# A change to a kernel

A Trainium2 kernel in Tile for eight cores. Each change is traced through the code before it is run; then its result is given, and at the end why.

## The inputs

From the reference program:

~~~python
kernel_name = 'mk_adaln_d1_jaxref_r4_297c4b'
~~~

The reference program's inputs, by name, type and shape, before any split over the cores:

~~~text
L0_attn_hidden_states: bfloat16 [2, 2048, 256]
L0_attn_ln_gamma: bfloat16 [256]
L0_attn_ln_beta: bfloat16 [256]
L0_attn_W_qkv: bfloat16 [768, 256]
L0_attn_b_qkv: bfloat16 [768]
L0_attn_W_out: bfloat16 [256, 256]
L0_attn_b_out: bfloat16 [256]
L0_ffn_gate_w: bfloat16 [8, 256]
L0_ffn_gate_b: bfloat16 [8]
L0_ffn_w1: bfloat16 [8, 256, 256]
L0_ffn_b1: bfloat16 [8, 256]
L0_ffn_w2: bfloat16 [8, 256, 256]
L0_ffn_b2: bfloat16 [8, 256]
L0_ffn_w3: bfloat16 [8, 256, 256]
L0_ffn_b3: bfloat16 [8, 256]
L0_c: bfloat16 [2, 256]
L0_wmod: bfloat16 [256, 1536]
~~~

## The kernel

This version passes the check below.

~~~python
import numpy as np
import concourse.bass as bass
import concourse.tile as tile
from concourse import mybir
from concourse.libnrt import (
    PhysicalAddress,
    get_dma_mask_from_physical,
    logical_to_physical_core_id,
)
from concourse.masks import make_identity
F32 = mybir.dt.float32
BF = mybir.dt.bfloat16
U32 = mybir.dt.uint32
ALU = mybir.AluOpType
ACTF = mybir.ActivationFunctionType
ET = mybir.EngineType
EPS = 1e-5
VW = 17
SLOT = 512 + 2 * 16 * VW
BLOCKS = [(0, 0, 128), (1, 0, 128), (2, 0, 128), (3, 0, 128)]
HALF, POS = (0, 0, 1, 1), (0, 1, 0, 1)
KEYS = [(0, 0), (0, 1), (0, 2), (0, 3)]
KEYS += [(d, t) for x in (0, 2) for d in (1, 2, 3) for t in (x, x + 1)]
RATE = 0.9
def input_shard_spec():
    return {
        "L0_attn_hidden_states": ("core_a", ("core_b", "hbm"), None),
        "L0_c": ("core_a", None),
    }
def _phys(arm, r):
    chip = arm.logical - arm.logical % 8
    return logical_to_physical_core_id(chip + r, arm.node_id_4, trn_type="TRN2")
def _engines(mask, n, taken=0):
    mine = [e for e in range(16) if (mask & ~taken) >> e & 1][:n]
    assert len(mine) == n
    return sum(1 << e for e in mine)
def kernel(tc, ins, outs):
    nc = tc.nc
    V, S, P, T = nc.vector, nc.scalar, nc.gpsimd, nc.tensor
    g = lambda n: ins["L0_" + n]
    x_d, c_d, wmod_d = g("attn_hidden_states"), g("c"), g("wmod")
    out_d = outs[0]
    nb = len(BLOCKS)
    with (
        tc.sbuf_pool(name="sb", bufs=1) as sb,
        tc.sbuf_pool(name="wk", bufs=2) as wk,
        tc.psum_pool(name="ps", bufs=1) as ps,
    ):
        rot = [6, 7]
        def bank(k, shape, dt=F32, name="bk"):
            return ps.tile(shape, dt, offset=2048 * k, name=name)
        def otile(shape, dt=F32):
            rot.append(rot.pop(0))
            return bank(rot[-1], shape, dt, "o")
        res = sb.tile([128, 4, 256], BF, name="res")
        gbuf = sb.tile([128, 4, 8, 256], BF, name="gbuf")
        rslow = sb.tile([128, 4, 256], BF, name="rslow")
        gslow = sb.tile([128, 4, 8, 256], BF, name="gslow")
        rall = sb.tile([128, 4, 17], F32, name="rall")
        flag = sb.tile([128, 2], BF, name="flag")
        gflag = sb.tile([128, 8, 2], BF, name="gflag")
        ok = sb.tile([1, 1], mybir.dt.int32, name="ok")
        cc = sb.tile([128, 2], BF, name="cc")
        nc.scalar.dma_start(out=cc[:], in_=c_d[0].rearrange("(c p) -> p c", p=128))
        xt = sb.tile([128, 4, 256], BF, name="xt")
        xv = x_d[0].rearrange("(t p) f -> p t f", p=128)
        nc.sync.dma_start(out=xt[:, 0:2], in_=xv[:, 0:2])
        wm = sb.tile([128, 2, 512], BF, name="wm")
        wm2 = sb.tile([128, 2, 1024], BF, name="wm2")
        wmv = wmod_d[:, :].rearrange("(c p) n -> p c n", p=128)
        nc.sync.dma_start(out=wm[:], in_=wmv[:, :, 0:512])
        wqkv = sb.tile([128, 6, 256], BF, name="wqkv")
        wqv = g("attn_W_qkv")[:, :].rearrange("(n p) f -> p n f", p=128)
        nc.sync.dma_start(out=wqkv[:, 0:4], in_=wqv[:, 0:4])
        pcol = sb.tile([128, 10], BF, name="pcol")
        nc.sync.dma_start(out=pcol[:, 0:2], in_=g("attn_ln_gamma")[:].rearrange("(c p) -> p c", p=128))
        nc.sync.dma_start(out=xt[:, 2:4], in_=xv[:, 2:4])
        nc.sync.dma_start(out=wqkv[:, 4:6], in_=wqv[:, 4:6])
        nc.sync.dma_start(out=pcol[:, 2:4], in_=g("attn_ln_beta")[:].rearrange("(c p) -> p c", p=128))
        nc.sync.dma_start(out=pcol[:, 4:10], in_=g("attn_b_qkv")[:].rearrange("(c p) -> p c", p=128))
        tab = np.zeros((128, 14), np.float32)
        par = (np.arange(128) // 16) % 2
        tab[:, 0] = 0.25 * (par == 0)
        tab[:, 1] = 0.25 * (par == 1)
        tab[:, 2:10] = np.arange(8)
        for r in range(4):
            tab[32 * r : 32 * r + 32, 10 + r] = 1.0
        tab_d = nc.inline_tensor(tab)
        ct = sb.tile([128, 14], F32, name="ct")
        nc.sync.dma_start(ct[:], tab_d[:])
        nc.sync.dma_start(out=wm2[:], in_=wmv[:, :, 512:1536])
        wo = sb.tile([128, 2, 256], BF, name="wo")
        nc.sync.dma_start(out=wo[:], in_=g("attn_W_out")[:, :].rearrange("(n p) f -> p n f", p=128))
        rows = sb.tile([24, 256], BF, name="rows")
        nc.sync.dma_start(out=rows[0:8, :], in_=g("ffn_gate_w")[:, :])
        nc.sync.dma_start(out=rows[8:16, :], in_=g("ffn_b1")[:, :])
        nc.sync.dma_start(out=rows[16:24, :], in_=g("ffn_b2")[:, :])
        bo = sb.tile([128, 256], BF, name="bo")
        nc.sync.dma_start(out=bo[:], in_=g("attn_b_out")[:].partition_broadcast(128))
        gateb = sb.tile([128, 8], BF, name="gateb")
        nc.sync.dma_start(out=gateb[:], in_=g("ffn_gate_b")[:].partition_broadcast(128))
        b3 = sb.tile([8, 256], BF, name="b3")
        nc.sync.dma_start(out=b3[:], in_=g("ffn_b3")[:, :])
        w1 = sb.tile([128, 8, 2, 256], BF, name="w1")
        w2 = sb.tile([128, 8, 2, 256], BF, name="w2")
        w3 = sb.tile([128, 8, 2, 256], BF, name="w3")
        order = tc.manual_schedule(engines={ET.PE, ET.Activation, ET.DVE, ET.Pool})
        order.__enter__()
        zeros = sb.tile([128, 512], BF, name="zeros")
        P.memset(zeros[:], 0.0)
        warm = sb.tile([128, 1], F32, name="warm")
        V.memset(warm[:], 0.0)
        S.activation(warm[:], warm[:], ACTF.Exp)
        negsel = sb.tile([128, 16], F32, name="negsel")
        nhalf = sb.tile([128, 4], F32, name="nhalf")
        V.memset(nhalf[:], -0.5)
        idb = sb.tile([128, 128], BF, name="idb")
        make_identity(nc, idb[:])
        kvs = [[sb.tile([128, SLOT], BF, name=f"kv{d}{x}") for x in "ab"] for d in range(4)]
        def vslot(t):
            return t[:, 512:SLOT].rearrange("p (t h e) -> p t h e", t=2, h=16)
        for x in range(2):
            P.memset(vslot(kvs[0][x])[:, :, :, 16:17], 1.0)
        idf = sb.tile([128, 128], F32, name="idf")
        make_identity(nc, idf[:])
        def rstd(dst, var, sl=slice(0, 128)):
            n = dst.shape[1]
            P.tensor_scalar(dst, var, EPS, None, op0=ALU.add)
            P.tensor_tensor(dst, dst, nhalf[sl, 0:n], op=ALU.pow)
        mv = sb.tile([128, 4, 2], F32, name="mv")
        rs = sb.tile([128, 4], F32, name="rs")
        def ln_stats(dst_mv, src):
            st = wk.tile([128, 6], F32, name="st", bufs=4)
            V.bn_stats(out=st[:], in_=src)
            V.bn_aggr(out=dst_mv, in_=st[:])
        def xhat(t, dst):
            nm = sb.tile([128, 1], F32, name=f"nm{t}")
            P.tensor_scalar(nm[:], mv[:, t, 0:1], rs[:, t : t + 1], -1.0, op0=ALU.mult, op1=ALU.mult)
            S.activation(dst, xt[:, t, :], ACTF.Identity, bias=nm[:], scale=rs[:, t : t + 1])
        ln_stats(mv[:, 0, :], xt[:, 0, :])
        rstd(rs[:, 0:1], mv[:, 0:1, 1])
        ex = sb.tile([128, 2], F32, name="ex")
        S.activation(ex[:], cc[:], ACTF.Exp, scale=-1.0)
        V.tensor_scalar(ex[:], ex[:], 1.0, None, op0=ALU.add)
        V.reciprocal(ex[:], ex[:])
        sbc = sb.tile([128, 2, 2, 128], BF, name="sbc")
        V.tensor_tensor(sbc[:, 0], ex[:].unsqueeze(2).to_broadcast([128, 2, 128]),
                        cc[:].unsqueeze(2).to_broadcast([128, 2, 128]), op=ALU.mult)
        shi = sbc[:, 0, :, 0]
        ln_stats(mv[:, 1, :], xt[:, 1, :])
        rstd(rs[:, 1:2], mv[:, 1:2, 1])
        sa = sb.tile([128, 256], F32, name="sa")
        c1 = sb.tile([128, 256], F32, name="c1")
        pms = [bank(6, [128, 256], name="pm"), bank(7, [128, 256], name="pm")]
        for half in (1, 0):
            for k in range(2):
                T.matmul(pms[half][:], lhsT=sbc[:, 0, k, :], rhs=wm[:, k, half * 256 : half * 256 + 256], start=k == 0, stop=k == 1)
        V.tensor_scalar(c1[:], pms[1][:], 1.0, None, op0=ALU.add)
        S.copy(sa[:], pms[0][:])
        n1 = sb.tile([128, 256], F32, name="n1")
        n3 = sb.tile([128, 256], F32, name="n3")
        xhat(1, n1[:])
        wT = sb.tile([128, 2, 768], BF, name="wT")
        wTr = sb.tile([128, 2, 512], BF, name="wTr")
        pw = [bank(c, [128, 768], BF, "pw") for c in range(2)]
        for ns in ((0, 1, 2, 3), (4, 5)):
            for c in range(2):
                for n in ns:
                    T.transpose(pw[c][:, n * 128 : n * 128 + 128], wqkv[:, n, c * 128 : c * 128 + 128], idb[:])
        colsa = sb.tile([128, 10], F32, name="colsa")
        def weights():
            V.tensor_copy(colsa[:, 0:2], pcol[:, 0:2])
            for c in range(2):
                S.activation(wT[:, c, :], pw[c][:], ACTF.Copy, scale=colsa[:, c : c + 1])
        def raw():
            V.tensor_copy(colsa[:, 2:10], pcol[:, 2:10])
            for c in range(2):
                S.copy(wTr[:, c, 0:256], pw[c][:, 0:256])
        h = sb.tile([128, 4, 256], F32, name="h")
        ys = sb.tile([128, 4, 256], BF, name="ys")
        xnT = sb.tile([128, 2, 4, 128], BF, name="xnT")
        qp = sb.tile([128, 2, 4, 2, 128], BF, name="qp")
        qz = [sb.tile([128, 4, 2, 2, 128], BF, name=f"qz{t}") for t in range(4)]
        bqc = sb.tile([128, 2], F32, name="bqc")
        mv2s, rs2s = {}, {}
        tmps = {}
        def stats_a(t):
            tmps[t] = tmp = wk.tile([128, 256], F32, name="tmp")
            V.scalar_tensor_tensor(tmp[:], xt[:, t, :], mv[:, t, 0:1], c1[:], op0=ALU.subtract, op1=ALU.mult)
        def stats(t):
            V.scalar_tensor_tensor(h[:, t, :], tmps[t][:], rs[:, t : t + 1], sa[:], op0=ALU.mult, op1=ALU.add)
        def stats2(t, between=None):
            mv2s[t] = mv2 = wk.tile([128, 2], F32, name="mv2", bufs=4)
            rs2s[t] = rs2 = wk.tile([128, 1], F32, name="rs2", bufs=4)
            st = wk.tile([128, 6], F32, name="st", bufs=4)
            V.bn_stats(out=st[:], in_=h[:, t, :])
            if between is not None:
                between()
            V.bn_aggr(out=mv2[:], in_=st[:])
            V.tensor_scalar(rs2[:], mv2[:, 1:2], EPS, None, op0=ALU.add)
            P.tensor_tensor(rs2[:], rs2[:], nhalf[:, 0:1], op=ALU.pow)
        def norm2(t):
            V.tensor_scalar(ys[:, t, :], h[:, t, :], mv2s[t][:, 0:1], rs2s[t][:], op0=ALU.subtract, op1=ALU.mult)
        turned = {}
        def turn(t):
            turned[t] = pt = bank(2 if t == 0 else 7, [128, 256], BF, "pt")
            for c in range(2):
                T.transpose(pt[:, c * 128 : c * 128 + 128], ys[:, t, c * 128 : c * 128 + 128], idb[:])
        def x_evac(t):
            V.tensor_copy(xnT[:, :, t, :], turned[t][:].rearrange("p (c q) -> p c q", c=2))
        def q_mm(t, pq):
            for n in range(2):
                for c in range(2):
                    T.matmul(pq[:, n * 128 : n * 128 + 128], lhsT=wT[:, c, n * 128 : n * 128 + 128],
                             rhs=xnT[:, c, t, :], start=c == 0, stop=c == 1)
        def q_evac(t, pq):
            for n in range(2):
                V.scalar_tensor_tensor(
                    qp[:, n, t], pq[:, n * 128 : n * 128 + 128].unsqueeze(1).to_broadcast([128, 2, 128]),
                    bqc[:, n : n + 1], ct[:, 0:2].unsqueeze(2).to_broadcast([128, 2, 128]),
                    op0=ALU.add, op1=ALU.mult)
        pkvs = {}
        def proj(t):
            if t == 0:
                pkvs["q"] = pq = bank(4, [128, 256], name="pq")
                q_mm(0, pq[:])
            pk = bank(3 if t == 0 else 5, [128, 256], name="pk")[:]
            pv = bank(5 if t == 0 else 6, [128, 256], name="pv")[:]
            pkvs[t] = pk, pv
            for n in range(2):
                for c in range(2):
                    T.matmul(pk[:, n * 128 : n * 128 + 128], lhsT=wT[:, c, 256 + n * 128 : 384 + n * 128],
                             rhs=xnT[:, c, t, :], start=c == 0, stop=c == 1)
        def proj_v(t):
            pv = pkvs[t][1]
            for c in range(2):
                T.matmul(pv, lhsT=xnT[:, c, t, :], rhs=wT[:, c, 512:768], start=c == 0, stop=c == 1)
        def k_evac(t):
            (S.copy if t == 0 else V.tensor_copy)(kvs[0][HALF[t]][:, 0:512].rearrange("p (n q) -> p n q", n=2)[:, :, POS[t] * 128 : POS[t] * 128 + 128],
                          pkvs[t][0].rearrange("p (n q) -> p n q", n=2))
        def v_evac(t):
            (S.copy if t < 1 else V.tensor_copy)(
                vslot(kvs[0][HALF[t]])[:, POS[t], :, 0:16], pkvs[t][1].rearrange("p (h d) -> p h d", h=16))
        cctx = tc.collective(replica_groups=[list(range(8))], shared_outs=[k[:] for ks in kvs[1:] for k in ks] + [gbuf[:], gslow[:], gflag[:]], sems=9 + nb)
        cx = cctx.__enter__()
        def send(x):
            for arm in tc.SwitchCoreId([ET.Pool]):
                me = arm.logical % 8
                taken = 0
                for d in range(1, 4):
                    ph = _phys(arm, me ^ d)
                    m = _engines(get_dma_mask_from_physical(arm.pa.phys, ph), 5, taken)
                    taken |= m
                    pa = PhysicalAddress.from_phys(ph)
                    cx.remote_dma_fused([bass.RemoteDMATransfer(
                        dma_engine_mask=m, srcs=[kvs[0][x][:]],
                        dsts=[bass.Dst(kvs[d][x][:], rid=pa.rid, pnc=pa.pnc, write_sem=cx.sems[3 * x + d - 1].sem)])])
            for d in range(3):
                cx.wait_inc(cx.sems[3 * x + d], 5, acquire=[kvs[d + 1][x][:]])
        def slot(kt):
            d, t = KEYS[kt]
            return kvs[d][HALF[t]][:]
        def kpos(kt):
            return POS[KEYS[kt][1]]
        def kslot(n, kt):
            o = n * 256 + kpos(kt) * 128
            return slot(kt)[:, o : o + 128]
        cols = sb.tile([128, 2, 24], F32, name="cols")
        ga = sb.tile([128, 256], F32, name="ga")
        gb = sb.tile([128, 256], F32, name="gb")
        gbb = sb.tile([128, 256], BF, name="gbb")
        modc = sb.tile([128, 4], F32, name="modc")
        woT = sb.tile([128, 2, 256], BF, name="woT")
        boe = sb.tile([128, 256], F32, name="boe")
        base = sb.tile([128, 4, 256], F32, name="base")
        wtmp = sb.tile([128, 4, 2, 2, 32], BF, name="wtmp")
        ind = sb.tile([8, 8, 128], BF, name="ind")
        ones = sb.tile([128, 128], BF, name="ones")
        def setup():
            for w, nm in ((w1, "ffn_w1"), (w2, "ffn_w2"), (w3, "ffn_w3")):
                P.tensor_copy(w[0:1, 0, 0, 0:1], kvs[1][1][0:1, 0:1])
                nc.sync.dma_start(out=w[:], in_=g(nm)[:, :, :].rearrange("e (c p) o -> p e c o", p=128))
            sf = sb.tile([128, 2], F32, name="sf")
            V.tensor_tensor(sf[:], ex[:], cc[:], op=ALU.mult)
            V.tensor_tensor(sbc[:, 1], sf[:].unsqueeze(2).to_broadcast([128, 2, 128]), sbc[:, 0], op=ALU.subtract)
            for t in range(4):
                if t:
                    pq = otile([128, 256])
                    q_mm(t, pq[:])
                    q_evac(t, pq[:])
                    yield 0.8, -9
                for r in range(4):
                    V.tensor_scalar(qz[t][:, r], qp[:, :, t], ct[:, 10 + r : 11 + r], None, op0=ALU.mult)
                spread.add(t)
                yield 0.8, -9
            pm2 = otile([128, 2, 256])
            for i, off in enumerate((0, 768)):
                for k in range(4):
                    T.matmul(pm2[:, i], lhsT=sbc[:, k // 2, k % 2, :], rhs=wm2[:, k % 2, off : off + 256], start=k == 0, stop=k == 3)
            src = wk.tile([128, 2, 256], F32, name="gsrc", bufs=1)
            V.tensor_copy(src[:], pm2[:])
            sg = wk.tile([128, 2, 256], F32, name="sg", bufs=1)
            V.tensor_scalar(sg[:], src[:], 0.0, 2.0, op0=ALU.is_ge, op1=ALU.mult)
            V.tensor_scalar(sg[:], sg[:], -1.0, None, op0=ALU.add)
            V.scalar_tensor_tensor(src[:], src[:], -1.0, src[:], op0=ALU.mult, op1=ALU.max)
            for i, dst in enumerate((ga, gb)):
                V.scalar_tensor_tensor(dst[:], src[:, i], 0.25, sg[:, i], op0=ALU.max, op1=ALU.mult)
            yield 1.2, 0.3
            pv = otile([128, 2, 256], BF)
            for c in range(2):
                for n in range(2):
                    T.transpose(pv[:, c, n * 128 : n * 128 + 128], wqkv[:, 4 + n, c * 128 : c * 128 + 128], idb[:])
            V.tensor_copy(wTr[:, :, 256:512], pv[:])
            yield 1.2, 0.3
            woN = sb.tile([128, 2, 256], BF, name="woN")
            pw = otile([128, 2, 256], BF)
            for c in range(2):
                for n in range(2):
                    T.transpose(pw[:, c, n * 128 : n * 128 + 128], wo[:, n, c * 128 : c * 128 + 128], idb[:])
            V.tensor_copy(woN[:], pw[:])
            for i in range(4):
                V.tensor_copy(wtmp[:, i], wo[:, i % 2, :].rearrange("o (t r e) -> o r t e", t=2, r=4)[:, 2 * (i // 2) : 2 * (i // 2) + 2])
            yield 1.2, 0.3
            pbv = otile([128, 2])
            for n in range(2):
                for c in range(2):
                    T.matmul(pbv[:, n : n + 1], lhsT=wTr[:, c, 256 + n * 128 : 384 + n * 128], rhs=pcol[:, 2 + c : 3 + c],
                             start=c == 0, stop=c == 1)
            bvc = sb.tile([128, 2], F32, name="bvc")
            V.tensor_tensor(bvc[:], pbv[:], colsa[:, 8:10], op=ALU.add)
            bvb = sb.tile([128, 2, 128], BF, name="bvb")
            V.tensor_copy(bvb[:], bvc[:].unsqueeze(2).to_broadcast([128, 2, 128]))
            yield 0.6, -9
            pb = otile([128, 256])
            for c in range(2):
                T.matmul(pb[:], lhsT=bvb[:, c, :], rhs=woN[:, c, :], start=c == 0, stop=c == 1)
            V.tensor_tensor(boe[:], pb[:], bo[:], op=ALU.add)
            for t in range(4):
                P.tensor_tensor(base[:, t, :], h[:, t, :], boe[:], op=ALU.add)
                P.tensor_tensor(base[:, t, :], base[:, t, :], ga[:], op=ALU.mult)
                P.tensor_tensor(base[:, t, :], base[:, t, :], xt[:, t, :], op=ALU.add)
            yield 0.6, -9
            pw = otile([128, 2, 256], BF)
            for c in range(2):
                for n in range(2):
                    T.transpose(pw[:, c, n * 128 : n * 128 + 128], wtmp[:, 2 * c + n].rearrange("p a b c -> p (a b c)"), idb[:])
            V.tensor_tensor(woT[:], pw[:], ga[:].unsqueeze(1).to_broadcast([128, 2, 256]), op=ALU.mult)
            yield 0.6, -9
            pt = otile([128, 2, 24], BF)
            for c in range(2):
                T.transpose(pt[:, c, :], rows[:, c * 128 : c * 128 + 128], idb[0:24, 0:24])
            V.tensor_copy(cols[:], pt[:])
            yield 0.6, -9
            pc = otile([128, 4])
            for j in range(4):
                off = 256 + 128 * j
                for k in range(2):
                    T.matmul(pc[:, j : j + 1], lhsT=wm2[:, k, off : off + 128], rhs=shi[:, k : k + 1], start=k == 0, stop=k == 1)
            V.tensor_copy(modc[:, 0:2], pc[:, 0:2])
            V.tensor_scalar(modc[:, 2:4], pc[:, 2:4], 1.0, None, op0=ALU.add)
            V.tensor_copy(gbb[:], gb[:])
            V.tensor_copy(ind[:], idb[0:8, 0:8].unsqueeze(2).to_broadcast([8, 8, 128]))
            V.memset(ones[:], 1.0)
            V.tensor_tensor(b3[:], b3[:], gbb[0:8], op=ALU.mult)
            yield 0.6, -9
            for e in range(8):
                V.tensor_tensor(w3[:, e], w3[:, e], gbb[:].unsqueeze(1).to_broadcast([128, 2, 256]), op=ALU.mult)
                yield 0.6, -9
        sent = []
        def flush_out(b):
            blk, p0, nq = BLOCKS[b]
            od = out_d[:, :, :].rearrange("a (r b p) f -> b p (a r) f", r=4, p=128)
            nc.sync.dma_start(out=od[blk][p0 : p0 + nq], in_=gbuf[p0 : p0 + nq, blk])
        tail = []
        def finish(b):
            if slow:
                return
            blk, p0, nq = BLOCKS[b]
            sl = slice(p0, p0 + nq)
            if b == nb - 1:
                for k in range(2):
                    hs = slice(64 * k, 64 * k + 64)
                    inc = cx.remote_dma_broadcast_einops(
                        gbuf[hs, blk], res[hs, blk, :], remote_sem=cx.sems[(6 + b, 8 + nb)[k]], repeat="R p f -> S p R f")
                    cx.wait_inc(cx.sems[(6 + b, 8 + nb)[k]], inc, acquire=[gbuf[hs, blk]])
                flush_out(b - 1)
                return
            sent.append(cx.remote_dma_broadcast_einops(
                gbuf[sl, blk], res[sl, blk, :], remote_sem=cx.sems[6 + b], repeat="R p f -> S p R f"))
            if b:
                flush_out(b - 1)
            cx.wait_inc(cx.sems[6 + b], sent[b], acquire=[gbuf[sl, blk]])
        slow = []
        gated = set()
        def guard():
            cl = wk.tile([128, 68], F32, name="cl", bufs=1)
            flat = rall[:].rearrange("p a b -> p (a b)")
            c2 = wk.tile([128, 68], F32, name="c2", bufs=1)
            P.tensor_scalar(cl[:], flat, 1e-33, None, op0=ALU.is_ge)
            P.tensor_scalar(c2[:], flat, 1e30, None, op0=ALU.is_le)
            P.tensor_tensor(c2[:], cl[:], c2[:], op=ALU.mult)
            return c2
        def guard2(c2):
            V.tensor_reduce(flag[:, 0:1], c2[:], axis=mybir.AxisListType.X, op=ALU.min)
            P.tensor_copy(flag[:, 1:2], flag[:, 0:1])
            fsent = cx.remote_dma_broadcast_einops(
                gflag[:], flag[:], remote_sem=cx.sems[6 + nb], repeat="R p f -> S p R f")
            cx.wait_inc(cx.sems[6 + nb], fsent, acquire=[gflag[:]])
        def verdict():
            pf = otile([1, 16])
            T.matmul(pf[:], lhsT=ones[:, 0:1], rhs=gflag[:].rearrange("p a b -> p (a b)"), start=True, stop=True)
            return pf
        def verdict2(pf):
            okf = wk.tile([1, 1], F32, name="okf", bufs=1)
            V.tensor_reduce(okf[:], pf[:], axis=mybir.AxisListType.X, op=ALU.min)
            V.tensor_scalar(ok[:], okf[:], 127.5, None, op0=ALU.is_ge)
        def redo():
            slow.append(True)
            V.tensor_scalar(negsel[:], idb[:, 0:16], -1.0, None, op0=ALU.mult)
            V.tensor_tensor(negsel[:], negsel[:], idb[:, 16:32], op=ALU.subtract)
            nonlocal ctx
            for b, (t, p0, nq) in enumerate(BLOCKS):
                ctx = bank(5, [128, 512], name="ctx")
                V.memset(ctx[:], 0.0)
                sl = slice(p0, p0 + nq)
                m = wk.tile([128, 16], F32, name="rowmax")
                part = wk.tile([128, 8], F32, name="part")
                for hd in range(16):
                    n, r, par_ = hd // 8, hd % 8 // 2, hd % 2
                    for s in range(8):
                        sp = bank(s % 4, [128, 256], name="smax")
                        T.matmul(sp[sl], lhsT=qz[t][:, r, n, par_, sl], rhs=kvs[s // 2][s % 2][:, n * 256 : n * 256 + 256],
                                 start=True, stop=True)
                        V.tensor_reduce(part[sl, s : s + 1], sp[sl], axis=mybir.AxisListType.X, op=ALU.max)
                    V.tensor_reduce(m[sl, hd : hd + 1], part[sl], axis=mybir.AxisListType.X, op=ALU.max)
                mp = wk.tile([128, 128], BF, name="mparts")
                V.memset(mp[:], 0.0)
                V.tensor_copy(mp[sl, 0:16], m[sl])
                V.tensor_tensor(m[sl], m[sl], mp[sl, 0:16], op=ALU.subtract)
                V.tensor_copy(mp[sl, 16:32], m[sl])
                mt = otile([128, 128], BF)
                T.transpose(mt[:], mp[:], idb[:])
                mz = wm2[:].rearrange("p a (b c) -> p (a b) c", c=128)
                for hd in range(16):
                    V.tensor_scalar(mz[:, hd, 0:nq], mt[:, sl], negsel[:, hd : hd + 1], None, op0=ALU.mult)
                for kt in range(16):
                    pts = []
                    for r in range(4):
                        sp = bank(r, [128, 4 * nq], name="sslow")
                        for n in range(2):
                            T.matmul(sp[:, n * 2 * nq : (n + 1) * 2 * nq].rearrange("p (a q) -> p a q", a=2),
                                     lhsT=kslot(n, kt), rhs=qz[t][:, r, n, :, sl], start=True, stop=False)
                            T.matmul(sp[:, n * 2 * nq : (n + 1) * 2 * nq].rearrange("p (a q) -> p a q", a=2),
                                     lhsT=ones[:], rhs=mz[:, 8 * n + 2 * r : 8 * n + 2 * r + 2, 0:nq], start=False, stop=True)
                        pt = wk.tile([128, 1536], BF, name="pt", bufs=6)
                        S.activation(pt[:, 0 : 4 * nq], sp[:], ACTF.Exp)
                        pts.append(pt)
                    for r in range(4):
                        for ii in range(4):
                            hd = 8 * (ii // 2) + 2 * r + ii % 2
                            T.matmul(ctx[32 * ii : 32 * ii + VW, r * nq : r * nq + nq],
                                     lhsT=vslot(slot(kt))[:, kpos(kt), hd, :], rhs=pts[r][:, ii * nq : ii * nq + nq],
                                     start=kt == 0 and r == 0, stop=kt == 15, skip_group_check=True)
                for _ in post(b):
                    pass
                for _ in side.pop():
                    pass
            inc = 0
            for blk in range(4):
                inc += cx.remote_dma_broadcast_einops(
                    gslow[:, blk], rslow[:, blk, :], remote_sem=cx.sems[7 + nb], repeat="R p f -> S p R f")
            cx.wait_inc(cx.sems[7 + nb], inc, acquire=[gslow[:]])
            od = out_d[:, :, :].rearrange("a (r b p) f -> b p (a r) f", r=4, p=128)
            for blk in range(4):
                nc.sync.dma_start(out=od[blk], in_=gslow[:, blk])
        kept, early = [], []
        def keep(n):
            if tail and not slow:
                if not kept:
                    kept.append(bank(4, [128, 512], name="keep"))
                for _ in range(n):
                    T.matmul(kept[0][:], lhsT=idb[:], rhs=w1[:, 0].rearrange("p a b -> p (a b)"),
                             start=True, stop=True)
        def post(b):
            blk, p0, nq = BLOCKS[b]
            sl = slice(p0, p0 + nq)
            cT = early[0] if early and not slow else wk.tile([128, 4, 128], BF, name="cT")
            r0 = 2 if early and not slow else 0
            src = ctx[:, 0 : 4 * nq].rearrange("p (r q) -> p r q", r=4)
            V.tensor_copy(cT[:, r0:, 0:nq], src[:, r0:])
            keep(3)
            yield 0.6, 0.1
            tp = otile([128, 16, 32], BF)
            for r in range(4):
                T.transpose(tp[sl, 4 * r : 4 * r + 4, :].rearrange("p a b -> p (a b)"), cT[:, r, 0:nq], idb[:])
            rden = rall[:, blk, 0:16]
            V.reciprocal(rden[sl], tp[sl, :, 16])
            cn = wk.tile([128, 16, 16], BF, name="cn")
            V.tensor_tensor(cn[sl], tp[sl, :, 0:16], rden[sl].unsqueeze(2).to_broadcast([nq, 16, 16]), op=ALU.mult)
            keep(4)
            yield 0.6, 0.2
            tp2 = otile([128, 2, 128], BF)
            cnf = cn[sl].rearrange("p a b -> p (a b)")
            for c in range(2):
                T.transpose(tp2[:, c, 0:nq], cnf[:, c * 128 : c * 128 + 128], idb[sl, sl])
            cnT = wk.tile([128, 2, 128], BF, name="cnT")
            V.tensor_copy(cnT[:, :, 0:nq], tp2[:, :, 0:nq])
            keep(2)
            yield 0.2, 0.2
            ao = otile([128, 256])
            for c in range(2):
                T.matmul(ao[sl], lhsT=cnT[:, c, 0:nq], rhs=woT[:, c, :], start=c == 0, stop=c == 1)
            x1 = wk.tile([128, 256], F32, name="x1", bufs=4)
            V.tensor_tensor(x1[sl], ao[sl], base[sl, blk, :], op=ALU.add)
            mv = wk.tile([128, 2], F32, name="mvp")
            st = wk.tile([128, 6], F32, name="stp")
            V.bn_stats(out=st[sl], in_=x1[sl])
            V.bn_aggr(out=mv[sl], in_=st[sl])
            rs = rall[:, blk, 16:17]
            V.tensor_scalar(rs[sl], mv[sl, 1:2], EPS, None, op0=ALU.add)
            P.tensor_tensor(rs[sl], rs[sl], nhalf[sl, 0:1], op=ALU.pow)
            yield 0.9, 1.9
            keep(8)
            if b == nb - 1 and not slow:
                c2 = guard()
            z = wk.tile([128, 256], F32, name="z")
            V.tensor_scalar(z[sl], x1[sl], mv[sl, 0:1], rs[sl], op0=ALU.subtract, op1=ALU.mult)
            h2f = wk.tile([128, 2, 128], F32, name="h2f")
            h2 = wk.tile([128, 2, 128], BF, name="h2", bufs=4)
            zts = []
            for c in range(2):
                zt = otile([128, 128])
                T.transpose(zt[:, 0:nq], z[sl, c * 128 : c * 128 + 128], idf[sl, sl])
                if tail and not slow:
                    zts.append(zt)
                    if c:
                        S.activation(h2[:, 1, :], zt[:], ACTF.Identity, scale=modc[:, 3:4], bias=modc[:, 1:2])
                    else:
                        V.tensor_scalar(h2[:, 0, :], zt[:], modc[:, 2:3], modc[:, 0:1], op0=ALU.mult, op1=ALU.add)
                else:
                    V.tensor_scalar(h2f[:, c, 0:nq], zt[:, 0:nq], modc[:, 2 + c : 3 + c], modc[:, c : c + 1],
                                    op0=ALU.mult, op1=ALU.add)
            if zts:
                for c in range(2):
                    V.tensor_scalar(h2f[:, c, :], zts[c][:], modc[:, 2 + c : 3 + c], modc[:, c : c + 1],
                                    op0=ALU.mult, op1=ALU.add)
            else:
                V.tensor_copy(h2[:, :, 0:nq], h2f[:, :, 0:nq])
            cw = wk.tile([128, 8], F32, name="cw", bufs=4)
            cwT = wk.tile([8, 128], BF, name="cwT", bufs=4)
            def gate_a():
                lgp = otile([128, 8])
                for c in range(2):
                    T.matmul(lgp[sl], lhsT=h2f[:, c, 0:nq], rhs=cols[:, c, 0:8], start=c == 0, stop=c == 1)
                lg = wk.tile([128, 8], F32, name="lg")
                V.tensor_tensor(lg[sl], lgp[sl], gateb[sl], op=ALU.add)
                mx = wk.tile([128, 8], F32, name="mx")
                V.max(out=mx[sl], in_=lg[sl])
                ix = wk.tile([128, 8], U32, name="ix")
                V.max_index(out=ix[sl], in_max=mx[sl], in_values=lg[sl])
                ixf = wk.tile([128, 2], F32, name="ixf")
                V.tensor_copy(ixf[sl], ix[sl, 0:2])
                nm = wk.tile([128, 1], F32, name="nm")
                V.tensor_scalar(nm[sl], mx[sl, 0:1], -1.0, None, op0=ALU.mult)
                return lg, nm, ixf
            def gate_b(lg, nm, ixf):
                pe = wk.tile([128, 8], F32, name="pe")
                den = wk.tile([128, 1], F32, name="den")
                S.activation(pe[sl], lg[sl], ACTF.Exp, bias=nm[sl], accum_out=den[sl])
                return pe, den, ixf
            def gate2(pe, den, ixf):
                V.reciprocal(den[sl], den[sl])
                m2 = wk.tile([128, 8], F32, name="m2")
                P.tensor_scalar(cw[sl], ct[sl, 2:10], ixf[sl, 0:1], pe[sl, 0:1], op0=ALU.is_equal, op1=ALU.mult)
                P.tensor_scalar(m2[sl], ct[sl, 2:10], ixf[sl, 1:2], pe[sl, 1:2], op0=ALU.is_equal, op1=ALU.mult)
                cwb = wk.tile([128, 8], BF, name="cwb")
                P.tensor_tensor(cw[sl], cw[sl], m2[sl], op=ALU.add)
                P.tensor_scalar(cw[sl], cw[sl], den[sl], None, op0=ALU.mult)
                P.tensor_copy(cwb[sl], cw[sl])
                return cwb
            def bias3(cwb):
                cwp = otile([8, 128], BF)
                T.transpose(cwp[:, 0:nq], cwb[sl], idb[sl, sl])
                (S.copy if tail and not slow else V.tensor_copy)(cwT[:, 0:nq], cwp[:, 0:nq])
            if tail:
                side.append(ffn(b, h2, x1, cw, cwT))
            yield 1.2, 0.7
            ga_ = gate_a()
            if not tail:
                side.append(ffn(b, h2, x1, cw, cwT))
                ready[side[-1]] = max(clock["dve"], clock["t"] + 0.3) + 0.5
            yield 0.7, 0.5
            gt = gate_b(*ga_)
            yield 0.1, 0.6
            cwb = gate2(*gt)
            if b == nb - 1 and not slow:
                guard2(c2)
            yield 0.1, 1.0
            for _ in range(6 if tail and not slow else 0):
                yield 0, 0
            bias3(cwb)
            keep(2)
            gated.add((bool(slow), b))
            yield 0.2, 0
        def ffn(b, h2, x1, cw, cwT):
            blk, p0, nq = BLOCKS[b]
            sl = slice(p0, p0 + nq)
            acc = wk.tile([128, 256], F32, name="acc", bufs=2)
            ep = 256 // nq
            count = [0]
            def layer(p, w, src, bcol):
                po = otile([128, ep, 2, nq])
                for j in range(ep):
                    for o in range(2):
                        for c in range(2):
                            T.matmul(po[:, j, o, :], lhsT=w[:, p * ep + j, c, o * 128 : o * 128 + 128],
                                     rhs=src(j)[:, c, 0:nq], start=c == 0, stop=c == 1)
                dst = wk.tile([128, ep, 2, nq], BF, name="hid", bufs=6)
                count[0] += 1
                for j in range(ep):
                    for o in range(2):
                        bias = cols[:, o, bcol + p * ep + j : bcol + p * ep + j + 1]
                        if tail and count[0] % 2:
                            S.activation(dst[:, j, o, :], po[:, j, o, :], ACTF.Relu, bias=bias)
                        else:
                            V.tensor_scalar(dst[:, j, o, :], po[:, j, o, :], bias, 0.0, op0=ALU.add, op1=ALU.max)
                return dst
            def layer3(e, srcs):
                po = otile([128, 2, 256])
                for j in range(2):
                    for c in range(2):
                        T.matmul(po[sl, j], lhsT=srcs[j][:, c, :], rhs=w3[:, e + j, c, :], start=c == 0, stop=c == 1)
                for j in range(2):
                    dst = (rslow if slow else res)[sl, blk, :] if e + j == 7 else acc[sl]
                    V.scalar_tensor_tensor(dst, po[sl, j], cw[sl, e + j : e + j + 1], acc[sl], op0=ALU.mult, op1=ALU.add)
            h1, hh2 = {}, {}
            np_ = 8 // ep
            if tail and not slow and b == nb - 1:
                for p in range(np_):
                    h1[p] = layer(p, w1, lambda j: h2[:], 8)
                    yield 0, 0
                for p in range(4):
                    hh2[p] = layer(p, w2, lambda j: h1[p][:, j], 16)
                    yield 0, 0
                while (bool(slow), b) not in gated:
                    yield 0, 0
                cwbc = wk.tile([128, 8, 128], BF, name="cwbc", bufs=1)
                for k in range(2):
                    pcw = otile([128, 4, 128])
                    for e in range(4):
                        T.matmul(pcw[:, e], lhsT=ind[:, 4 * k + e, :], rhs=cwT[:], start=True, stop=True)
                    S.copy(cwbc[:, 4 * k : 4 * k + 4], pcw[:])
                keep(2)
                pz = bank(5, [128, 256], name="pz")
                T.matmul(pz[:], lhsT=cwT[:], rhs=b3[:], start=True, stop=False)
                for p in range(np_):
                    hs = wk.tile([128, 2, 2, 128], BF, name="hs", bufs=4)
                    V.tensor_tensor(hs[:], hh2[p][:], cwbc[:, 2 * p : 2 * p + 2].unsqueeze(2).to_broadcast([128, 2, 2, 128]), op=ALU.mult)
                    if p == 0:
                        pf = verdict()
                    elif p == 3:
                        verdict2(pf)
                    for j in range(2):
                        for c in range(2):
                            T.matmul(pz[:], lhsT=hs[:, j, c, :], rhs=w3[:, 2 * p + j, c, :], start=False,
                                     stop=(p, j, c) == (3, 1, 1))
                V.tensor_tensor(res[:, blk, :], pz[:], x1[:], op=ALU.add)
                finish(b)
                return
            for p in range(np_ + 2):
                if p < np_:
                    h1[p] = layer(p, w1, lambda j: h2[:], 8)
                    yield 1.04, -9
                if 1 <= p < np_ + 1:
                    hh2[p - 1] = layer(p - 1, w2, lambda j: h1[p - 1][:, j], 16)
                    yield 1.04, -9
                while p == 2 and (bool(slow), b) not in gated:
                    yield 0, -9
                if p == 2:
                    pz = otile([128, 256])
                    T.matmul(pz[sl], lhsT=cwT[:, 0:nq], rhs=b3[:], start=True, stop=True)
                    V.tensor_tensor(acc[sl], pz[sl], x1[sl], op=ALU.add)
                    yield 0.5, -9
                if 2 <= p:
                    for k in range(0, ep, 2):
                        layer3((p - 2) * ep + k, [hh2[p - 2][:, k], hh2[p - 2][:, k + 1]])
                        yield 0.9, -9
                    if b == nb - 1 and not slow and p == 3:
                        verdict()
            finish(b)
        jobs = []
        for b, (t, p0, nq) in enumerate(BLOCKS):
            w = 128 // nq
            jobs += [(b, tuple(range(kt, kt + w)), r) for kt in range(0, 16, w) for r in range(4)]
        units = []
        for b in range(nb):
            mine = [j for j in jobs if j[0] == b]
            while mine:
                n = 2 if len(units) % 2 or len(units) in (0, 2) or len(mine) in (2, 4) else 3
                units.append(mine[:n])
                mine = mine[n:]
        spread = set()
        side, chain = [setup()], []
        def qk(u, js, dense):
            sp = bank(3 * (u % 2), [128, 1024 if u % 2 else 1536], name="sp")
            cur = [[] for _ in js]
            for jj, (b, kts, r) in enumerate(js):
                t, p0, nq = BLOCKS[b]
                for k, kt in enumerate(kts):
                    for n in range(2):
                        o = jj * 512 + k * 4 * nq + n * 2 * nq
                        dst = sp[:, o : o + 2 * nq].rearrange("p (a q) -> p a q", a=2)
                        if dense and t in spread:
                            cur[jj].append((dst, kslot(n, kt), qz[t][:, r, n, :, p0 : p0 + nq]))
                        else:
                            cur[jj].append((dst, kslot(n, kt)[32 * r : 32 * r + 32, :],
                                            qp[32 * r : 32 * r + 32, n, t, :, p0 : p0 + nq]))
            for m in range(max(len(c) for c in cur)):
                for c in cur:
                    if m < len(c):
                        T.matmul(c[m][0], lhsT=c[m][1], rhs=c[m][2], start=True, stop=True)
            return sp
        def pvm(js, pt):
            for jj, (b, kts, r) in enumerate(js):
                t, p0, nq = BLOCKS[b]
                for k, kt in enumerate(kts):
                    for ii in range(4):
                        hd = 8 * (ii // 2) + 2 * r + ii % 2
                        o = jj * 512 + k * 4 * nq + ii * nq
                        T.matmul(ctx[32 * ii : 32 * ii + VW, r * nq : r * nq + nq],
                                 lhsT=vslot(slot(kt))[:, kpos(kt), hd, :], rhs=pt[:, o : o + nq],
                                 start=kt == 0 and r == 0, stop=kt == 15, skip_group_check=True)
                if kts[-1] == 15 and r == 3:
                    gen = post(b)
                    chain.append(gen)
                    advance(gen, chain)
                    return True
        ready, clock = {}, {"t": 0.0, "dve": 0.0}
        def advance(gen, queue):
            w = next(gen, None)
            if w is None:
                queue.remove(gen)
                return False
            cost, lat = w
            clock["dve"] = max(clock["dve"], clock["t"] + 0.3) + cost
            ready[gen] = clock["dve"] + lat
            return True
        clock["c"] = 0.0
        def chain_step():
            if chain and ready.get(chain[0], 0) <= clock["t"]:
                busy = ffn_active()
                if busy and clock["dve"] > clock["t"] + 0.3:
                    return
                advance(chain[0], chain)
                if busy:
                    clock["c"] -= 0.4
        def ffn_active():
            return side and side[0].__name__ == "ffn" and ready.get(side[0], 0) <= clock["t"]
        def step(u):
            chain_step()
            setting = side and side[0].__name__ == "setup"
            clock["c"] = min(clock["c"] + (1.0 if setting or u >= 84 else RATE), 2.0)
            if side and ready.get(side[0], 0) <= clock["t"] and clock["c"] >= 1.0:
                clock["c"] -= 1.0
                if not advance(side[0], side) and side:
                    advance(side[0], side)
        pend = []
        def unit(u):
            clock["u"] = u
            js = units[u]
            dense = (u > 7 and u % 2 == 1 and not ffn_active()) or u > 102
            sp = qk(u, js, dense)
            pt = wk.tile([128, 1536], BF, name="pt", bufs=6)
            n = 512 * len(js)
            S.activation(pt[:, 0:n], sp[:, 0:n], ACTF.Exp)
            if u > 4:
                chain_step()
            if u % 2 == 0 and u > 4:
                while len(pend) > 1:
                    if pvm(*pend.pop(0)):
                        break
                clock["t"] += 0.6
            if u > 4:
                step(u)
            clock["t"] += 0.44 * n / 512 + 0.05 - (0.6 if u % 2 == 0 and u > 4 else 0)
            pend.append((js, pt))
            if dense and js[0][1][0] > 2 and u < len(units) - 1 and not ffn_active():
                T.matmul(ctx[:], lhsT=zeros[:, 0:128], rhs=zeros[:], start=False, stop=False, skip_group_check=True)
        pb0 = bank(7, [128, 2], name="pb0")
        def idle(n, k):
            t = bank(k, [128, 512], name="idt")
            for _ in range(n):
                T.matmul(t[:], lhsT=idb[:], rhs=wm[:, 0, :], start=True, stop=True)
        def affine(t, n):
            P.tensor_tensor(h[:, t, :], n[:], sa[:], op=ALU.add)
        stats_a(0)
        weights()
        stats(0)
        P.tensor_tensor(n1[:], n1[:], c1[:], op=ALU.mult)
        stats2(0)
        raw()
        ln_stats(mv[:, 2, :], xt[:, 2, :])
        affine(1, n1)
        norm2(0)
        idle(6, 6)
        turn(0)
        ln_stats(mv[:, 3, :], xt[:, 3, :])
        rstd(rs[:, 2:4], mv[:, 2:4, 1])
        stats2(1, lambda: x_evac(0))
        for n in range(2):
            for c in range(2):
                T.matmul(pb0[:, n : n + 1], lhsT=wTr[:, c, n * 128 : n * 128 + 128], rhs=pcol[:, 2 + c : 3 + c],
                         start=c == 0, stop=c == 1)
        proj(0)
        V.tensor_tensor(bqc[:], pb0[:], colsa[:, 4:6], op=ALU.add)
        stats_a(2)
        q_evac(0, pkvs["q"][:])
        k_evac(0)
        proj_v(0)
        v_evac(0)
        xhat(3, n3[:])
        P.tensor_tensor(n3[:], n3[:], c1[:], op=ALU.mult)
        affine(3, n3)
        idle(2, 6)
        unit(0)
        unit(1)
        norm2(1)
        turn(1)
        stats(2)
        x_evac(1)
        stats2(2)
        idle(2, 6)
        proj(1)
        idle(2, 7)
        k_evac(1)
        unit(2)
        unit(3)
        stats2(3, lambda: norm2(2))
        turn(2)
        x_evac(2)
        proj_v(1)
        v_evac(1)
        send(0)
        norm2(3)
        proj(2)
        proj_v(2)
        k_evac(2)
        turn(3)
        unit(4)
        x_evac(3)
        v_evac(2)
        proj(3)
        proj_v(3)
        k_evac(3)
        v_evac(3)
        send(1)
        ctx = bank(5, [128, 512], name="ctx")
        V.memset(ctx[:], 0.0)
        for u in range(5, len(units)):
            unit(u)
        rot[:] = [6, 7, 3, 2, 0, 1]
        tail.append(True)
        for p in pend[:-1]:
            pvm(*p)
        assert all(r > 1 for _, _, r in pend[-1][0])
        early.append(wk.tile([128, 4, 128], BF, name="cT"))
        V.tensor_copy(early[0][:, 0:2], ctx[:, 0:256].rearrange("p (r q) -> p r q", r=2))
        keep(1)
        pvm(*pend[-1])
        while chain or side:
            for queue in (chain, side):
                for gen in queue[:2] if queue is chain else queue[:1]:
                    advance(gen, queue)
        order.__exit__(None, None, None)
        okv = nc.values_load(ok[0:1, 0:1], min_val=0, max_val=1)
        with tc.If(okv == 0) as cmp:
            redo()
        with cmp.Else():
            od = out_d[:, :, :].rearrange("a (r b p) f -> b p (a r) f", r=4, p=128)
            for k, eng in enumerate((nc.sync, nc.scalar)):
                hs = slice(64 * k, 64 * k + 64)
                eng.dma_start(out=od[3][hs], in_=gbuf[hs, 3])
        cctx.__exit__(None, None, None)
~~~

## The check

Each version is built for the chip and then run in the instruction-level simulator with its race detector on. The run must end, and the outputs must be finite and agree with the reference within bounds. A version can fail by a data race, a semaphore race, a deadlock, NaN or inf, wrong values, a read of memory that it has not written, or a refusal by the build. The simulator fills memory that was never written with NaN and refuses most reads of bytes that still belong to an earlier tile. Tile gives a tile its slot at its first write; tiles of one tag take their slots in the order in which the code first writes them, while other ready work may be reordered; a deadlock over slots is found when the kernel is built.

## Change 1, to the kernel above

~~~diff
--- before.py
+++ after.py
@@ -569,6 +569,16 @@
                 S.activation(pe[sl], lg[sl], ACTF.Exp, bias=nm[sl], accum_out=den[sl])
                 return pe, den, ixf
             def gate2(pe, den, ixf):
+                if tail and not slow:
+                    m1 = wk.tile([128, 8], F32, name="m1", bufs=1)
+                    m2 = wk.tile([128, 8], F32, name="m2")
+                    cwb = wk.tile([128, 8], BF, name="cwb")
+                    P.tensor_scalar(pe[:, 0:2], pe[:, 0:2], den[:], None, op0=ALU.divide)
+                    P.tensor_scalar(m1[:], ct[:, 2:10], ixf[:, 0:1], pe[:, 0:1], op0=ALU.is_equal, op1=ALU.mult)
+                    P.tensor_scalar(m2[:], ct[:, 2:10], ixf[:, 1:2], pe[:, 1:2], op0=ALU.is_equal, op1=ALU.mult)
+                    P.tensor_tensor(cwb[:], m1[:], m2[:], op=ALU.add)
+                    P.tensor_tensor(cw[:], m1[:], m2[:], op=ALU.add)
+                    return cwb
                 V.reciprocal(den[sl], den[sl])
                 m2 = wk.tile([128, 8], F32, name="m2")
                 P.tensor_scalar(cw[sl], ct[sl, 2:10], ixf[sl, 0:1], pe[sl, 0:1], op0=ALU.is_equal, op1=ALU.mult)
@@ -596,7 +606,7 @@
             if b == nb - 1 and not slow:
                 guard2(c2)
             yield 0.1, 1.0
-            for _ in range(6 if tail and not slow else 0):
+            for _ in range(4 if tail and not slow else 0):
                 yield 0, 0
             bias3(cwb)
             keep(2)
@@ -644,27 +654,32 @@
                     yield 0, 0
                 while (bool(slow), b) not in gated:
                     yield 0, 0
+                po = otile([128, 2, 256])
+                for j in range(2):
+                    for c in range(2):
+                        T.matmul(po[:, j], lhsT=hh2[0][:, j, c, :], rhs=w3[:, j, c, :], start=c == 0, stop=c == 1)
                 cwbc = wk.tile([128, 8, 128], BF, name="cwbc", bufs=1)
-                for k in range(2):
-                    pcw = otile([128, 4, 128])
-                    for e in range(4):
-                        T.matmul(pcw[:, e], lhsT=ind[:, 4 * k + e, :], rhs=cwT[:], start=True, stop=True)
-                    S.copy(cwbc[:, 4 * k : 4 * k + 4], pcw[:])
+                for e0, e1 in ((4, 8), (2, 4)):
+                    pcw = otile([128, e1 - e0, 128])
+                    for e in range(e0, e1):
+                        T.matmul(pcw[:, e - e0], lhsT=ind[:, e, :], rhs=cwT[:], start=True, stop=True)
+                    S.copy(cwbc[:, e0:e1], pcw[:])
                 keep(2)
                 pz = bank(5, [128, 256], name="pz")
                 T.matmul(pz[:], lhsT=cwT[:], rhs=b3[:], start=True, stop=False)
-                for p in range(np_):
+                for p in (2, 3, 1):
                     hs = wk.tile([128, 2, 2, 128], BF, name="hs", bufs=4)
                     V.tensor_tensor(hs[:], hh2[p][:], cwbc[:, 2 * p : 2 * p + 2].unsqueeze(2).to_broadcast([128, 2, 2, 128]), op=ALU.mult)
-                    if p == 0:
+                    if p == 2:
                         pf = verdict()
-                    elif p == 3:
-                        verdict2(pf)
                     for j in range(2):
                         for c in range(2):
                             T.matmul(pz[:], lhsT=hs[:, j, c, :], rhs=w3[:, 2 * p + j, c, :], start=False,
-                                     stop=(p, j, c) == (3, 1, 1))
-                V.tensor_tensor(res[:, blk, :], pz[:], x1[:], op=ALU.add)
+                                     stop=(p, j, c) == (1, 1, 1))
+                for j in range(2):
+                    V.scalar_tensor_tensor(acc[:], po[:, j], cw[:, j : j + 1], x1[:] if j == 0 else acc[:], op0=ALU.mult, op1=ALU.add)
+                verdict2(pf)
+                V.tensor_tensor(res[:, blk, :], pz[:], acc[:], op=ALU.add)
                 finish(b)
                 return
             for p in range(np_ + 2):
~~~

### Trace

1. The diff in order.
 (a) `gate2` gains a branch under `tail and not slow`: new tag `m1` ([128,8] F32, bufs=1), tags `m2` and `cwb` as before, an in-place divide of `pe[:, 0:2]` by `den`, and two Pool adds writing `cwb` and `cw`.
 (b) The empty yields before `bias3` go from 6 to 4.
 (c) The block-3 tail of `ffn` gains `po = otile([128, 2, 256])` with four matmuls for experts 0 and 1.
 (d) `cwbc` is filled for experts 4..7, then 2..3, not 0..7.
 (e) The `pz` loop runs p = 2, 3, 1; `verdict` moves to p == 2 and stop to (1, 1, 1).
 (f) Two V operations form `acc` from `po`, `cw` and `x1`; `verdict2` follows; `res` becomes `pz + acc`.

2. (a), values. Before: cw = (onehot1·pe0 + onehot2·pe1)·(1/den). After: pe0/den and pe1/den first, then onehot1·pe0' + onehot2·pe1'. These are equal apart from rounding. `V.reciprocal(den)` is skipped only inside the returning branch, so den is still the raw sum written by `accum_out=den[sl]`. Is anything else reading `pe` columns 0 and 1 afterwards? `pe` is returned only to `gate2`. `cwb` formerly was a cast of the F32 `cw`; now the add writes BF directly, with the same single rounding. The BF output of an elementwise add is not an accumulation, and `b3` is already multiplied into BF.

3. (a), legality. Pool operands are `pe`, `den`, `ct`, `ixf`, `m1`, `m2`, `cw`, `cwb`, all in SBUF, so the rule that GpSimd cannot touch PSUM is kept. `den` is a [P,1] F32 pointer scalar, as it was in the old multiply. The only new operation is `ALU.divide` on Pool; the Trainium skill does not say whether Pool takes it, though the printed code has Pool doing `pow` in F32. A small doubt remains there. Where a Pool operation reads what an earlier one wrote, it does so on the same partitions, so the stale-read warning about cores reading partitions of another core does not arise, and the framework adds its waits besides.

4. (a), the slices. The branch uses `[:]` where the old lines used `[sl]`. BLOCKS gives p0 = 0, nq = 128 for all four blocks, so sl is slice(0, 128): identical. In `redo`, `slow` is non-empty, so the old branch runs there. `m1` is therefore written for block 3 (or at most a late block 2), each use being read within the same call, so one slot suffices. Growth is 32 bytes per partition.

5. (b). Rounds of the closing `while chain or side`, when `side[0]` is `ffn(3)` at once: round 1, post emits z and appends ffn, which emits h1[0]; round 2, gate_a with h1[1]; round 3, gate_b with h1[2]; round 4, gate2 with h1[3]; rounds 5 to 8, four empty yields with hh2[0..3]; round 9, `bias3` and `gated.add`, then ffn resumes and finds the gate open. With 6 yields that was round 11. Could ffn run its tail before `cwT` exists? The line `while (bool(slow), b) not in gated` closes that on any interleaving, and `gated.add` stands after `bias3` and after `guard2`.

6. (b), banks. `cwp` now comes after hh2[3]'s `po` in either schedule. Each earlier `otile` (zt, lgp, layer po) has its last read emitted in the segment that allocates it, so a shift of two rounds cannot put a later allocation ahead of an unread tile.

7. (c), does the long-lived `po` get its bank reused? `rot` has six entries, [6, 7, 3, 2, 0, 1] in some rotation. After `po`: `pcw` (+1), `pcw` (+2), `pf` (+3). The bank would recur only at +6. The chain's post(3) has passed `gated.add`, with no `otile` left, and ffn has no yield in this part. `pz` is at bank 5 and `kept` at bank 4, outside the rotation. `po` is 2·256·4 = 2048 bytes, one bank.

8. (c), accumulation. j = 0: start at c = 0, stop at c = 1; then j = 1 starts in the same bank and quadrants. The skill's PSUM page says `first_mm` clears bits over the whole bank but not data; the j = 0 group is already complete, so its sums stay. hh2[0] has shape [128, ep=2, 2, 128], so `hh2[0][:, j, c, :]` is [128,128], and w3 index j is expert j for p = 0. The pairing is right. w3 was scaled by `gbb` in `setup`, so this path carries the same gate.

9. (d). First trip e0, e1 = 4, 8: pcw [128,4,128], copied to cwbc[:, 4:8]. Last trip 2, 4: pcw [128,2,128], copied to cwbc[:, 2:4]. cwbc[:, 0:2] is never written. Is it read? Reads are cwbc[:, 2p:2p+2]: p = 2 gives 4:6, p = 3 gives 6:8, p = 1 gives 2:4. The unwritten quarter has no reader.

10. (e). `pz` starts with the `b3` matmul (start=True, stop=False); then 3·2·2 = 12 matmuls with start=False, the last being p = 1, j = 1, c = 1, which matches the stop test. No other start occurs in bank 5 between. Experts 4,5, then 6,7, then 2,3 are summed here; 0,1 in `po`; the b3 bias for all eight through `cwT`. Each is counted exactly once. `hs` has bufs=4 and three tiles.

11. (e), `verdict`. `pf` is bound on the first trip, p = 2, before `verdict2(pf)`. The matmul waits for the gflag arrival, whose sends were emitted in `guard2` by every core earlier, without depending on any peer's verdict. On V the order is hs, hs, hs, acc, acc, verdict2, res; before, verdict2 also preceded `res` and `finish`. No cycle across cores. `ok` is written before `values_load` after the order closes.

12. (f), `acc`. In block 3's tail it was formerly never written; who writes it first now? j = 0: acc = po[:,0]·cw[:,0] + x1; j = 1: acc = po[:,1]·cw[:,1] + acc, in place, element by element. The first read follows the first write. Each instruction has one PSUM tensor input, so the two-PSUM limit holds, and every operand starts at partition 0. Slot: tag `acc`, bufs=2; blocks 0 to 2 took slots earlier, and side runs generators one after another with block 2's last read before its `finish`, so a free slot exists. `redo` takes four more in sequence after this one's last read. `res = pz + acc` has one PSUM input, and x1 enters exactly once.

13. (f), `cw`. Pool writes it after `cwb`, so it is later than cwT's input; V's read is of the tracked tile `cw` and is ordered by its dependency. cw[:, 0:1] and [:, 1:2] are experts 0 and 1, matching po.

14. Weighing. No step led to a failure. The riskiest new access is the late read of `po`, closed by three allocations against six banks in `rot`; the unwritten cwbc[:, 0:2] is closed by the order (2, 3, 1). The remaining doubt is the Pool divide at build. The forecast is that the version passes.

Verdict before the run: it passes the check (chance of passing: 87 in 100).

### Result

The version was refused by the build.

~~~text
AssertionError: tensor_scalar on nc.gpsimd: op0=divide and op1=bypass must each be one of bypass, add, subtract, mult, max, min, is_equal, is_gt, is_ge, is_le, is_lt, the Pool engine's TENSOR_SCALAR op set (neuron-cc: NCC_IXCG966 "Instruction engine check failed (Pool)"; a bit-vector op pair is a Vector-engine-only form there, NCC_IBIR766). not_equal and the bit-vector ops run on nc.vector.tensor_scalar; divide, pow, mod and abs_max on neither engine's tensor_scalar
~~~

## Trying a fix

The message refuses a `tensor_scalar` on `nc.gpsimd` whose op0 is `divide` and op1 `bypass`; it says that neither engine's `tensor_scalar` takes `divide`. The only line of that form is the one the change adds to `gate2`, `P.tensor_scalar(pe[:, 0:2], pe[:, 0:2], den[:], None, op0=ALU.divide)`. Step 3 left it as a doubt, and the `pow` it compared with goes through `P.tensor_tensor`. The other printed `P.tensor_scalar` calls use add, mult, `is_equal`, `is_ge` and `is_le`, all in the list. The repair has to scale both numerators by 1/`den` with allowed operations. `V.reciprocal` on `den`, as the old branch has it, followed by a Pool multiply does so. Moving the divide to `V.tensor_scalar` would be refused too.

~~~diff
--- before.py
+++ after.py
@@ -574,5 +574,6 @@
                     m2 = wk.tile([128, 8], F32, name="m2")
                     cwb = wk.tile([128, 8], BF, name="cwb")
-                    P.tensor_scalar(pe[:, 0:2], pe[:, 0:2], den[:], None, op0=ALU.divide)
+                    V.reciprocal(den[:], den[:])
+                    P.tensor_scalar(pe[:, 0:2], pe[:, 0:2], den[:], None, op0=ALU.mult)
                     P.tensor_scalar(m1[:], ct[:, 2:10], ixf[:, 0:1], pe[:, 0:1], op0=ALU.is_equal, op1=ALU.mult)
                     P.tensor_scalar(m2[:], ct[:, 2:10], ixf[:, 1:2], pe[:, 1:2], op0=ALU.is_equal, op1=ALU.mult)
~~~

Both operations now stand in forms that the passing kernel already uses: a reciprocal of `den` on V and a Pool multiply by a pointer scalar. The tracked tile `den` orders V after the accumulator output and Pool after V. No tile or bank is added. The two roundings differ little from one division. What remains is a fault in the rest of the change that the build had not reached, which steps 7 to 12 make unlikely. Chance of passing: 88 in 100.

The patched version passed the check.

The run confirms that the form with `op0=ALU.divide` was what the build refused, and that the rest of the change, including the late read of `po`, passes the check; the patched version was not run on a chip. The patch cures the fault for the check. It gives up the single division for a reciprocal and a multiply, one more V instruction. The printed code shows no other place to mend.

## Why change 1 failed

The rule comes from the message: in a Pool `tensor_scalar`, each of the two ops must belong to that instruction's own set. What the engine takes in a `tensor_tensor` does not count. Before the change, `gate2` formed the quotient with `V.reciprocal(den[sl], den[sl])` and a Pool multiply, which kept the lines inside that set. The fault is met while the kernel is being built.

On a chip. The build refuses this version, so no program exists and nothing reaches a chip.

The trace in hindsight. Step 3 went wrong. It named the new operation and let it through because "the printed code has Pool doing `pow` in F32". That precedent does not carry over: every printed `pow` is a `P.tensor_tensor`, for example `P.tensor_tensor(dst, dst, nhalf[sl, 0:n], op=ALU.pow)`, with the exponent held in the tensor `nhalf`. The message refuses `pow` too in `tensor_scalar`, on either engine.

The printed code gave signs before the run. `rstd` pairs `P.tensor_scalar` with `ALU.add` and then turns to `tensor_tensor` for the power, and the old `gate2` lines take a reciprocal and multiply. They suggest the rule; the full op set is only in the message.

Step 14 carried the doubt but ranked the life of `po` as the riskiest access. Step 5 misnumbers its rounds: `pvm` advances `post(3)` only to its first yield, so `post` emits z in the fourth round of the closing loop at the earliest, not the first. The difference of two rounds and the step's conclusion stand. The patched version keeps the code that steps 5 to 13 argue for, and it passed.

To carry over. When a change puts an ALU op on a Pool `tensor_scalar`, check it against that instruction's own op set; the same engine running such an op through `tensor_tensor` does not show that it is allowed.
